# Full-precision attention-times-V product, with its operand buffers, semaphores and the setup copies of the weights rearranged

A Trainium2 kernel in raw Bass, reviewed for correctness before it was run.

## The reference

~~~python
import numpy as np
import jax
import jax.numpy as jnp
def _softmax(x, axis=-1):
    return jax.nn.softmax(x, axis=axis)
def _gelu(x):
    return jax.nn.gelu(x, approximate=True)
def _silu(x):
    return jax.nn.silu(x)
def _sigmoid(x):
    return jax.nn.sigmoid(x)
def _layernorm(x, axis=-1, eps=1e-05):
    m = jnp.mean(x, axis=axis, keepdims=True)
    v = jnp.var(x, axis=axis, keepdims=True)
    return (x - m) / jnp.sqrt(v + eps)
def _scatter_add(tgt, idx, src, axis=0):
    return tgt.at[idx].add(src)
def _segment_sum(src, seg, n):
    return jax.ops.segment_sum(src, seg, n)
kernel_name = 'mk_cond_seq_d1_seqx_r2_5cddd0'
def setup_inputs(seed: int=0):
    np.random.seed(seed)
    _w = jnp.asarray
    def _rec_inputs():
        import jax
        import jax.numpy as jnp
        _rk = jax.random.key(seed)
        x = 7.22e-05 + 1 * jax.random.normal(jax.random.fold_in(_rk, 1), (64, 128, 512), jnp.float32)
        _lenS = 128 - jax.random.randint(jax.random.fold_in(_rk, 7), (64,), 0, max(1, 128 // 4) + 1, jnp.int32)
        _lenS2 = 128 - jax.random.randint(jax.random.fold_in(_rk, 8), (64,), 0, max(1, 128 // 4) + 1, jnp.int32)
        cond_1024 = 0.0061147 + 1.02565 * jax.random.normal(jax.random.fold_in(_rk, 11), (64, 512), jnp.float32)
        return (x, cond_1024)
    x, cond_1024 = _rec_inputs()
    def _L0_cond_setup():
        import jax, jax.numpy as jnp
        import numpy as np
        DIM = 512
        MLP_RATIO = 4
        EPS = 1e-06
        def rmsnorm(x, w):
            return x * jax.lax.rsqrt(jnp.mean(x * x, axis=-1, keepdims=True) + EPS) * w
        def film(x, cond, w, b):
            ss = cond @ w + b
            scale, shift = jnp.split(ss, 2, axis=-1)
            return x * (1.0 + scale[:, None, :]) + shift[:, None, :]
        key = jax.random.key(seed)
        ks = jax.random.split(key, 16)
        B, N, D = (4, 1024, DIM)
        H = D * MLP_RATIO
        s = lambda fan_in: 1.0 / np.sqrt(fan_in)
        return {'x': jax.random.normal(ks[0], (B, N, D), jnp.float32), 'cond': jax.random.normal(ks[1], (B, D), jnp.float32), 'norm1_w': jnp.ones((D,), jnp.float32), 'film1_w': jax.random.normal(ks[2], (D, 2 * D), jnp.float32) * s(D), 'film1_b': jnp.zeros((2 * D,), jnp.float32), 'q_w': jax.random.normal(ks[3], (D, D), jnp.float32) * s(D), 'q_b': jnp.zeros((D,), jnp.float32), 'k_w': jax.random.normal(ks[4], (D, D), jnp.float32) * s(D), 'k_b': jnp.zeros((D,), jnp.float32), 'v_w': jax.random.normal(ks[5], (D, D), jnp.float32) * s(D), 'v_b': jnp.zeros((D,), jnp.float32), 'proj_w': jax.random.normal(ks[6], (D, D), jnp.float32) * s(D), 'proj_b': jnp.zeros((D,), jnp.float32), 'norm2_w': jnp.ones((D,), jnp.float32), 'film2_w': jax.random.normal(ks[7], (D, 2 * D), jnp.float32) * s(D), 'film2_b': jnp.zeros((2 * D,), jnp.float32), 'mlp_w1': jax.random.normal(ks[8], (D, H), jnp.float32) * s(D), 'mlp_b1': jnp.zeros((H,), jnp.float32), 'mlp_w2': jax.random.normal(ks[9], (H, D), jnp.float32) * s(H), 'mlp_b2': jnp.zeros((D,), jnp.float32)}
    _L0_cond_all = _L0_cond_setup()
    _L0_cond_in = {k: v for k, v in _L0_cond_all.items() if k in ('norm1_w', 'film1_w', 'film1_b', 'q_w', 'q_b', 'k_w', 'k_b', 'v_w', 'v_b', 'proj_w', 'proj_b', 'norm2_w', 'film2_w', 'film2_b', 'mlp_w1', 'mlp_b1', 'mlp_w2', 'mlp_b2')}
    del _L0_cond_all
    return {'x': x, 'cond_1024': cond_1024, 'L0_cond_norm1_w': _L0_cond_in['norm1_w'], 'L0_cond_film1_w': _L0_cond_in['film1_w'], 'L0_cond_film1_b': _L0_cond_in['film1_b'], 'L0_cond_q_w': _L0_cond_in['q_w'], 'L0_cond_q_b': _L0_cond_in['q_b'], 'L0_cond_k_w': _L0_cond_in['k_w'], 'L0_cond_k_b': _L0_cond_in['k_b'], 'L0_cond_v_w': _L0_cond_in['v_w'], 'L0_cond_v_b': _L0_cond_in['v_b'], 'L0_cond_proj_w': _L0_cond_in['proj_w'], 'L0_cond_proj_b': _L0_cond_in['proj_b'], 'L0_cond_norm2_w': _L0_cond_in['norm2_w'], 'L0_cond_film2_w': _L0_cond_in['film2_w'], 'L0_cond_film2_b': _L0_cond_in['film2_b'], 'L0_cond_mlp_w1': _L0_cond_in['mlp_w1'], 'L0_cond_mlp_b1': _L0_cond_in['mlp_b1'], 'L0_cond_mlp_w2': _L0_cond_in['mlp_w2'], 'L0_cond_mlp_b2': _L0_cond_in['mlp_b2']}
def reference(x, cond_1024, L0_cond_norm1_w, L0_cond_film1_w, L0_cond_film1_b, L0_cond_q_w, L0_cond_q_b, L0_cond_k_w, L0_cond_k_b, L0_cond_v_w, L0_cond_v_b, L0_cond_proj_w, L0_cond_proj_b, L0_cond_norm2_w, L0_cond_film2_w, L0_cond_film2_b, L0_cond_mlp_w1, L0_cond_mlp_b1, L0_cond_mlp_w2, L0_cond_mlp_b2):
    import jax
    import jax.numpy as jnp
    def _L0_cond_ref(x, cond, norm1_w, film1_w, film1_b, q_w, q_b, k_w, k_b, v_w, v_b, proj_w, proj_b, norm2_w, film2_w, film2_b, mlp_w1, mlp_b1, mlp_w2, mlp_b2):
        import jax, jax.numpy as jnp
        import numpy as np
        DIM = 512
        MLP_RATIO = 4
        EPS = 1e-06
        def rmsnorm(x, w):
            return x * jax.lax.rsqrt(jnp.mean(x * x, axis=-1, keepdims=True) + EPS) * w
        def film(x, cond, w, b):
            ss = cond @ w + b
            scale, shift = jnp.split(ss, 2, axis=-1)
            return x * (1.0 + scale[:, None, :]) + shift[:, None, :]
        B, N, D = x.shape
        x_in = x
        h = film(rmsnorm(x, norm1_w), cond, film1_w, film1_b)
        Q = h @ q_w + q_b
        K = h @ k_w + k_b
        V = h @ v_w + v_b
        scores = jnp.einsum('bnd,bmd->bnm', Q, K) * D ** (-0.5)
        attn = jax.nn.softmax(scores, axis=-1)
        out = jnp.einsum('bnm,bmd->bnd', attn, V)
        x = x_in + (out @ proj_w + proj_b)
        x_in = x
        h = film(rmsnorm(x, norm2_w), cond, film2_w, film2_b)
        h = jax.nn.gelu(h @ mlp_w1 + mlp_b1, approximate=False) @ mlp_w2 + mlp_b2
        return x_in + h
    x = _L0_cond_ref(x, cond_1024, L0_cond_norm1_w, L0_cond_film1_w, L0_cond_film1_b, L0_cond_q_w, L0_cond_q_b, L0_cond_k_w, L0_cond_k_b, L0_cond_v_w, L0_cond_v_b, L0_cond_proj_w, L0_cond_proj_b, L0_cond_norm2_w, L0_cond_film2_w, L0_cond_film2_b, L0_cond_mlp_w1, L0_cond_mlp_b1, L0_cond_mlp_w2, L0_cond_mlp_b2)
    return x
_drawn_inputs = setup_inputs
def setup_inputs(seed=0):
    import zlib
    import numpy as np
    out = dict(_drawn_inputs(seed))
    spreads = {'L0_cond_norm1_w': (1.0, 0.2),
     'L0_cond_film1_b': (0.0, 0.1),
     'L0_cond_q_b': (0.0, 0.1),
     'L0_cond_k_b': (0.0, 0.1),
     'L0_cond_v_b': (0.0, 0.1),
     'L0_cond_proj_b': (0.0, 0.1),
     'L0_cond_norm2_w': (1.0, 0.2),
     'L0_cond_film2_b': (0.0, 0.1),
     'L0_cond_mlp_b1': (0.0, 0.1),
     'L0_cond_mlp_b2': (0.0, 0.1)}
    factors = {}
    for name, (base, spread) in spreads.items():
        noise = np.random.default_rng([zlib.crc32(name.encode()), seed]).standard_normal(out[name].shape)
        drawn = base * np.exp(spread * noise) if base else spread * noise
        out[name] = jnp.asarray(drawn.astype(out[name].dtype))
    for name, factor in factors.items():
        out[name] = (out[name] * factor).astype(out[name].dtype)
    return out
~~~

## The kernel before

This version passed the check below.

Parts that the change does not touch are left out, as marked.

~~~python
from contextlib import ExitStack
import concourse.bass as bass
from concourse import mybir
F32 = mybir.dt.float32
F32R = mybir.dt.float32r
ACT = mybir.ActivationFunctionType
ALU = mybir.AluOpType
AX_X = mybir.AxisListType.X
P = 128
EPS = 1e-6
GB = 4
TOK = GB * P
WARM_UP = 10
STAGE = 2
BLK = 32
def column_map(KD, KH):
    at, out = 0, {}
    for name, n in (("n1", KD), ("f1b", 2 * KD), ("bq", KD), ("bk", KD), ("bv", KD),
                    ("n2", KD), ("f2b", 2 * KD), ("b1", KH)):
        out[name] = (at, at + n)
        at += n
    return out
def split3(hi_a, lo_a, hi_b, lo_b):
    return ((hi_a, hi_b), (hi_a, lo_b), (lo_a, hi_b))
def wait_used(engine, sem, uses):
    if not isinstance(uses, int) or uses > 0:
        engine.wait_ge(sem, uses)
def group_pairs(engine, pairs, body):
    for p in range(2):
# ... lines 30 to 35 left out
def cond_block_kernel(nc, x, xT, cols, rows, condT, wqT, wkT, wq, wk, wvT, wp, f1w, f2w, w1, w2, out, x2):
    B, N, D = x.shape
    H = w1.shape[1]
    KD, KH = D // P, H // P
    GROUPS = B // GB
    PAIRS = GROUPS // 2
    SCALE = float(D) ** -0.5
    assert P // BLK == KD and N == P and KD == GB and D == TOK and KH % 4 == 0
    cmap = column_map(KD, KH)
    with ExitStack() as ctx:
        def tensor(stack, name, shape, dt=F32):
            return stack.enter_context(nc.sbuf_tensor(name, shape, dt))
        def sem(name):
            return ctx.enter_context(nc.semaphore(name))
        def sems(name, n):
            return [sem(f"{name}{i}") for i in range(n)]
        def keep(name, shape, dt=F32):
            return tensor(ctx, name, shape, dt)
        vecs = keep("vecs", [P, cols.shape[1]])
        ident = keep("ident", [P, P])
# ... lines 56 to 62 left out
        coef = keep("coef", [P, 2 * KD, GB])
        h_hi = [keep(f"h_hi{p}", [P, KD, TOK], F32R) for p in range(2)]
        h_lo = [keep(f"h_lo{p}", [P, KD, TOK], F32R) for p in range(2)]
        with ExitStack() as early:
            xT_in = tensor(early, "xT_in", [P, KD, TOK])
        with ExitStack() as early:
            x_norm = [tensor(early, f"x_norm{r}", [P, D]) for r in range(2)]
            h_mlp = [tensor(early, f"h_mlp{r}", [P, KD, P]) for r in range(2)]
        x_row = keep("x_row", [P, D])
        blocks = keep("blocks", [P, D // BLK, 2, BLK])
        h_half = keep("h_half", [P, P // BLK, KD, 2, BLK])
        stage = [keep(f"stage{r}", [P, D]) for r in range(STAGE)]
        with ExitStack() as early:
            wqT_sb, wkT_sb, wvT_sb, wp_sb = (tensor(early, n, [P, KD, D]) for n in ("wqT", "wkT", "wvT", "wp"))
            f1w_sb, f2w_sb = (tensor(early, n, [P, KD, 2 * D]) for n in ("f1w", "f2w"))
        with ExitStack() as early:
            wqT_lo, wkT_lo, wvT_lo, wp_lo = (tensor(early, n, [P, KD, D], F32R)
                                             for n in ("wqT_lo", "wkT_lo", "wvT_lo", "wp_lo"))
        w1_hi, w1_lo = keep("w1_hi", [P, KD, H], F32R), keep("w1_lo", [P, KD, H], F32R)
        with ExitStack() as attn:
            def own(name, shape, dt=F32):
                return tensor(attn, name, shape, dt)
            qk_hi, qk_lo, vp_hi, vp_lo = (own(n, [P, KD, D], F32R) for n in ("qk_hi", "qk_lo", "vp_hi", "vp_lo"))
            film1 = own("film1", [P, 2 * KD, B])
            attn_bias = own("attn_bias", [P, D])
            wk_bq, wq_bk, bq_bk_terms = (own(n, [P, KD]) for n in ("wk_bq", "wq_bk", "bq_bk_terms"))
            bq_bk = own("bq_bk", [P, 1])
            h = own("h", [P, KD, TOK])
            key_bias = own("key_bias", [P, TOK])
            v_hi, v_lo = own("v_hi", [P, GB, D], F32R), own("v_lo", [P, GB, D], F32R)
            probs = own("probs", [P, GB, P])
            top, exp_bias, den, rden = (own(n, [P, GB]) for n in ("top", "exp_bias", "den", "rden"))
            pT_hi, pT_lo = own("pT_hi", [P, TOK], F32R), own("pT_lo", [P, TOK], F32R)
            with ExitStack() as early:
                condT_sb = tensor(early, "condT", [P, KD, B])
                row_hi, row_lo = (tensor(early, n, [P, D], F32R) for n in ("row_hi", "row_lo"))
                bp_wide = tensor(early, "bp_wide", [P, D])
                one_plus = tensor(early, "one_plus", [P, 2, KD])
            g = own("g", [P, KD, TOK])
        w2_hi, w2_lo = keep("w2_hi", [P, KH, D], F32R), keep("w2_lo", [P, KH, D], F32R)
        act_full = [keep(f"act_full{r}", [P, TOK]) for r in range(2)]
        act_hi = [keep(f"act_hi{r}", [P, TOK], F32R) for r in range(2)]
        act_lo = [keep(f"act_lo{r}", [P, TOK], F32R) for r in range(2)]
        def bank(name, shape):
            return ctx.enter_context(nc.psum_tensor(name, shape, F32))
        ring = [bank(f"ring{r}", [P, D]) for r in range(4)]
        turn = [bank(f"turn{r}", [P, KD, P]) for r in range(2)]
        score = bank("score", [P, GB, P])
        pT = bank("pT", [P, TOK])
        vec = score[:].rearrange("p b t -> p (b t)")
        film_ps = pT[:].rearrange("p (j b) -> p j b", j=2 * KD)
        hidden = [vec, pT[:]]
        loads = ("vecs", "condT", "f1w_shift", "f2w", "bp", "b2", "bq_row", "bk_row")
        loaded = {n: sem("loaded_" + n) for n in loads}
        qk_loaded = sems("qk_loaded", KD)
        f1w_loaded = sems("f1w_loaded", KD)
        wq_loaded, wk_loaded = sem("wq_loaded"), sem("wk_loaded")
        ident_zero, ident_done, const_done, warmed = (
            sem(n) for n in ("ident_zero", "ident_done", "const_done", "warmed"))
        row_added, row_hi_done, row_lo_done = (sem(n) for n in ("row_added", "row_hi_done", "row_lo_done"))
        prod_full, prod_hi, prod_lo = (sems(n, KD) for n in ("prod_full", "prod_hi", "prod_lo"))
        vec_done, row_full, row_read = (sem(n) for n in ("vec_done", "row_full", "row_read"))
        film_full, film_read, one_plus_done, bq_bk_done = (
            sem(n) for n in ("film_full", "film_read", "one_plus_done", "bq_bk_done"))
        wv_loaded = sems("wv_loaded", KD)
        weights_hi, weights_lo = sem("weights_hi"), sem("weights_lo")
        ones_r_done = sem("ones_r_done")
        xT_loaded, rstd_hi_done, rstd_lo_done, diag_done, spread, x_scaled, h_done = (
            sem(n) for n in ("xT_loaded", "rstd_hi_done", "rstd_lo_done", "diag_done", "spread", "x_scaled", "h_done"))
        h_last_done = sem("h_last_done")
        x_loaded, stored = ([sems(f"{n}{p}_", GB) for p in range(2)] for n in ("x_loaded", "stored"))
        summed, eps_added, rstd_done, normed, biased = (
            sem(n) for n in ("summed", "eps_added", "rstd_done", "normed", "biased"))
        turn_full, modulated = sems("turn_full", 2), sems("modulated", 2)
        transposed, moved = sem("transposed"), sem("moved")
        coef_ready, h_hi_done, h_lo_done = sem("coef_ready"), sem("h_hi_done"), sem("h_lo_done")
        ring_full, ring_read = sems("ring_full", 4), sems("ring_read", 4)
        key_bias_done, v_hi_done, scored, top_done, bias_done, exp_done = (
            sem(n) for n in ("key_bias_done", "v_hi_done", "scored", "top_done", "bias_done", "exp_done"))
        pT_full, pT_hi_done, pT_read, rden_done = (sem(n) for n in ("pT_full", "pT_hi_done", "pT_read", "rden_done"))
        piece_loaded, piece_hi, pieces_split = sems("piece_loaded", STAGE), sem("piece_hi"), sem("pieces_split")
        hidden_full, hidden_read = sems("hidden_full", 2), sems("hidden_read", 2)
        act_hi_done, act_lo_done, act_used = sems("act_hi_done", 2), sems("act_lo_done", 2), sems("act_used", 2)
        total_full, total_read = sems("total_full", GB), sems("total_read", GB)
        xT_chunks = xT.rearrange("(k p) n -> p k n", p=P)
        x_groups, x2_groups, out_groups = (a.rearrange("(g b) t d -> g t b d", b=GB) for a in (x, x2, out))
        def col(name):
            a, b = cmap[name]
            return vecs[:, a:b]
        def tokens(b):
            return slice(b * P, (b + 1) * P)
        wqT_hi, wkT_hi, wvT_hi, wp_hi = h_hi[1], h_lo[1], v_hi, v_lo
        wq_sb, wk_sb, bk_row, bq_row = wqT_sb, wkT_sb, stage[0], stage[1]
        row_terms = key_bias
        diag_hi, diag_lo = pT_hi, pT_lo
        square = turn[1][:].rearrange("p k t -> p (k t)")
        def before_mlp(n):
            return isinstance(n, int) and n == GROUPS - 1
        def piece(w_1, w_2, t):
            if t < KH:
                return w_1[:, :, t * P:(t + 1) * P]
            return w_2[:, t - KH, :].rearrange("p (a n) -> p a n", a=KD)
        def pool_low(n):
            return () if w1_pieces(n) else range(KD // 2)
        def stage_of(t):
            return stage[t % STAGE][:].rearrange("p (a n) -> p a n", a=KD)
        W1_AT = {n: range(c * KH // 4, (c + 1) * KH // 4) for c, n in enumerate((0, 1, GROUPS - 2, GROUPS - 1))}
        def w1_pieces(n):
            return W1_AT.get(n, ()) if isinstance(n, int) else ()
        SUM_AT, NORM_AT, FILM_AT, SPLIT_AT = 3, (4, 9), (8, 13), (9, 14)
        MOVES = (P // BLK) ** 2
        def h_mlp_of(n, b):
            if isinstance(n, int) and n == 0:
                return h_mlp[b % 2][:].rearrange("p k (t s) -> p k t s", s=BLK)
            return h_half[:, :, :, b % 2, :].rearrange("p t k s -> p k t s")
        def h_part(part, b):
            return part[:, :, tokens(b)].rearrange("p k (t s) -> p k t s", s=BLK)
        block = ctx.enter_context(nc.Block())
        @block.sync
        def _(sp):
# ... lines 183 to 186 left out
            def load_xT(n):
                sp.dma_start(xT_in[:], xT_chunks[:, :, bass.ds(TOK * n, TOK)]).then_inc(xT_loaded, 16)
            def load_piece(t):
                if t >= STAGE:
# ... lines 191 to 197 left out
            for j in range(KD):
                sp.dma_start(f1w_sb[:, :, tokens(j)], chunked(f1w)[:, :, tokens(j)]).then_inc(f1w_loaded[j], 16)
            for k in range(KD):
                sp.dma_start(wqT_sb[:, k, :], wqT[tokens(k), :]).then_inc(qk_loaded[k], 16)
                sp.dma_start(wkT_sb[:, k, :], wkT[tokens(k), :]).then_inc(qk_loaded[k], 16)
            sp.dma_start(vecs[:], cols).then_inc(loaded["vecs"], 16)
            sp.dma_start(f1w_sb[:, :, D:2 * D], chunked(f1w)[:, :, D:2 * D]).then_inc(loaded["f1w_shift"], 16)
            for k in range(KD):
                sp.dma_start(wvT_sb[:, k, :], wvT[tokens(k), :]).then_inc(wv_loaded[k], 16)
                sp.dma_start(wp_sb[:, k, :], wp[tokens(k), :]).then_inc(wv_loaded[k], 16)
            for b in range(GB):
                load(0, x_groups, 0, b)
# ... lines 210 to 219 left out
            def attention(n, p, i):
# ... lines 221 to 228 left out
                for b in range(GB):
                    sp.wait_ge(ring_read[b], 3 * n + 3)
                    sp.dma_start(x2_groups[n][:, b, :], x_in[p][:, b, :]).then_inc(stored[p][b], 16)
                if isinstance(i, int) and n == GROUPS - 1:
# ... lines 233 to 272 left out
        def _(pool):
# ... lines 274 to 291 left out
            def diagonals(m):
# ... lines 293 to 296 left out
                nc.gpsimd.tensor_tensor(rstd_lo[:], rstd[:], rstd_hi[:].bitcast(F32),
                                        ALU.subtract).then_inc(rstd_lo_done, 1)
                for part, diag in ((rstd_hi, diag_hi), (rstd_lo, diag_lo)):
                    if part is rstd_lo:
# ... lines 301 to 308 left out
            def split_piece(t):
# ... lines 310 to 312 left out
                nc.gpsimd.tensor_tensor(piece(w1_lo, w2_lo, t), stage_of(t), piece(w1_hi, w2_hi, t).bitcast(F32),
                                        ALU.subtract).then_inc(pieces_split, 1)
            def h_low(m, p, k):
                pool.wait_ge(h_hi_done, KD * m + k + 1)
                nc.gpsimd.tensor_tensor(h_lo[p][:, k, :], h[:, k, :], h_hi[p][:, k, :].bitcast(F32),
                                        ALU.subtract).then_inc(h_lo_done, 1)
            def attention(n, p, i):
                norm(n + 1)
# ... lines 321 to 330 left out
            def mlp(n, p, i):
                late = []
                if isinstance(n, int) and n == 0:
                    for b in range(GB):
                        pool.wait_ge(ring_read[b], 3 * GROUPS)
                    for t in range(KH, KH + KH // 2):
                        split_piece(t)
# ... lines 338 to 354 left out
        def _(pe):
            def product(bank_ap, steps, full):
                for t, (a, b) in enumerate(steps):
                    mm = pe.matmul(bank_ap, a, b, start=t == 0, stop=t == len(steps) - 1)
                if full is not None:
                    mm.then_inc(full, 1)
            def spread_rstd(m):
# ... lines 362 to 364 left out
                pe.matmul(rows_ps, ones_r[:], diag_hi[:], start=True, stop=False)
                pe.matmul(rows_ps, ones_r[:], diag_lo[:], start=False, stop=True).then_inc(spread, 1)
            def transpose_x(b):
                r = b % 2
# ... lines 369 to 376 left out
            def setup():
# ... lines 378 to 401 left out
                for k in range(KD):
                    if k == KD - 1:
                        pe.wait_ge(ones_r_done, 1)
                        spread_rstd(0)
                    weight_product(1, k, wvT_hi, wvT_lo, wp_hi, wp_lo)
                pe.wait_ge(row_hi_done, 1)
                pe.wait_ge(row_lo_done, 1)
                product(vec, [(ones_r[:], row_hi[:]), (ones_r[:], row_lo[:])], row_full)
                pe.wait_ge(loaded["f2w"], 16)
                pe.wait_ge(film_read, 2 * KD)
                for j in range(2 * KD):
                    film_product(f2w_sb, j)
            def g_product(n, p):
# ... lines 415 to 418 left out
                for j in range(KD):
                    if isinstance(n, int) and n == 0:
                        pe.wait_ge(prod_lo[j], 2)
                    wait_used(pe, ring_read[j], 3 * n)
                    for k in range(KD):
                        pe.matmul(ring[j][:], qk_hi[:, k, tokens(j)], h_hi[p][:, k, :], start=k == 0, stop=False)
                        pe.matmul(ring[j][:], qk_lo[:, k, tokens(j)], h_hi[p][:, k, :], start=False, stop=False)
                    pe.wait_ge(h_lo_done, GB * n + GB)
                    for k in range(KD):
                        mm = pe.matmul(ring[j][:], qk_hi[:, k, tokens(j)], h_lo[p][:, k, :],
                                       start=False, stop=k == KD - 1)
                    mm.then_inc(ring_full[j], 1)
            def v_product(n, p, b):
                pe.wait_ge(ring_read[b], 3 * n + 1)
                product(ring[b][:], [t for k in range(KD) for t in split3(
                    h_hi[p][:, k, tokens(b)], h_lo[p][:, k, tokens(b)], vp_hi[:, k, :], vp_lo[:, k, :])], ring_full[b])
            def scores(n):
                for j in range(KD):
                    pe.wait_ge(ring_read[j], 3 * n + 1)
                pe.wait_ge(key_bias_done, KD * n + KD)
                if isinstance(n, int) and n == 0:
                    pe.wait_ge(row_read, 1)
                    pe.wait_ge(ones_r_done, 1)
                wait_used(pe, exp_done, GB * n)
                for b in range(GB):
                    product(score[:, b, :],
                            [(g[:, k, tokens(b)], h[:, k, tokens(b)]) for k in range(KD)]
                            + [(key_bias[:, tokens(b)], ones_r[:].bitcast(F32))], scored if b == GB - 1 else None)
            def transpose_probs(n):
                pe.wait_ge(exp_done, GB * n + GB)
                if isinstance(n, int) and n == 0:
                    pe.wait_ge(film_read, 4 * KD)
                wait_used(pe, pT_read, n)
                for b in range(GB):
                    mm = pe.transpose(pT[:, tokens(b)], probs[:, b, :], ident[:])
                mm.then_inc(pT_full, 1)
            def output(n, b):
                pe.wait_ge(pT_read, n + 1)
                pe.wait_ge(ring_read[b], 3 * n + 2)
                product(ring[b][:], split3(pT_hi[:, tokens(b)], pT_lo[:, tokens(b)], v_hi[:, b, :], v_lo[:, b, :]),
                        ring_full[b])
            def attention(n, p, i):
                g_product(n, p)
                v_product(n, p, 0)
                scores(n)
                if not before_mlp(n):
                    spread_rstd(n + 1)
                v_product(n, p, 1)
                if before_mlp(n):
                    pe.wait_ge(x_scaled, KD * GROUPS)
                    transpose_x(0)
                    transpose_x(1)
                v_product(n, p, 2)
                if before_mlp(n):
                    transpose_x(2)
                    transpose_x(3)
                transpose_probs(n)
                v_product(n, p, 3)
                for b in range(GB):
                    output(n, b)
            def up(n, p, j):
                if j == 0:
                    pe.wait_ge(h_hi_done, GB * (GROUPS + n) + GB)
                    pe.wait_ge(h_lo_done, GB * (GROUPS + n) + GB)
                    if isinstance(n, int) and n == 0:
                        pe.wait_ge(exp_done, GB * GROUPS)
                        pe.wait_ge(pT_read, GROUPS)
                        pe.wait_ge(pieces_split, KH)
                wait_used(pe, hidden_read[j % 2], KH // 2 * n + j // 2)
                product(hidden[j % 2], [t for k in range(KD) for t in split3(
                    w1_hi[:, k, tokens(j)], w1_lo[:, k, tokens(j)], h_hi[p][:, k, :], h_lo[p][:, k, :])],
                    hidden_full[j % 2])
            def down(n, j):
# ... lines 492 to 495 left out
                if isinstance(n, int) and n == GROUPS - 1 and j == KH - 1:
                    pe.wait_ge(act_lo_done[r], use + 1)
                    for b in range(GB):
                        for t, (a, w) in enumerate(split3(act_hi[r][:, tokens(b)], act_lo[r][:, tokens(b)],
                                                          w2_hi[:, j, :], w2_lo[:, j, :])):
                            mm = pe.matmul(ring[b][:], a, w, start=False, stop=t == 2)
                        mm.then_inc(total_full[b], 1)
                    return
                for b in range(GB):
                    if j == 0:
                        wait_used(pe, total_read[b], n)
                    pe.matmul(ring[b][:], act_hi[r][:, tokens(b)], w2_hi[:, j, :], start=j == 0, stop=False)
                    pe.matmul(ring[b][:], act_hi[r][:, tokens(b)], w2_lo[:, j, :], start=False, stop=False)
                pe.wait_ge(act_lo_done[r], use + 1)
                for b in range(GB):
# ... lines 511 to 527 left out
        def _(act):
# ... lines 529 to 535 left out
            def modulate_last(m):
# ... lines 537 to 539 left out
                for b in range(GB):
                    last = nc.scalar.activation(h[:, k, tokens(b)], xT_in[:, k, tokens(b)], ACT.Identity,
                                                bias=coef[:, KD + k, b:b + 1], scale=coef[:, k, b:b + 1])
                last.then_inc(h_last_done, 1)
            def h_high(m, p, k):
                if k < KD - 1:
                    act.wait_ge(h_done, (KD - 1) * m + k + 1)
                else:
                    act.wait_ge(h_last_done, m + 1)
                nc.scalar.copy(h_hi[p][:, k, :], h[:, k, :]).then_inc(h_hi_done, 1)
            def h_high_mlp(n, p, b):
                act.wait_ge(modulated[b % 2], 2 * n + b // 2 + 1)
                nc.scalar.copy(h_part(h_hi[p], b), h_mlp_of(n, b)).then_inc(h_hi_done, 1)
            def modulate(n, b):
                act.wait_ge(coef_ready, GROUPS + n + 1)
                if isinstance(n, int) and n == 0:
                    act.wait_ge(turn_full[1], b // 2 + 1)
                    act.wait_ge(h_lo_done, GB * GROUPS + b - 1)
                    source = turn[1][:].rearrange("p k (t s) -> p k t s", s=BLK)
                else:
                    act.wait_ge(moved, 16 * MOVES * (2 * n - 2 + b // 2 + 1))
                    source = h_mlp_of(n, b)
                for k in range(KD):
                    last = nc.scalar.activation(h_mlp_of(n, b)[:, k], source[:, k], ACT.Identity,
                                                bias=coef[:, KD + k, b:b + 1], scale=coef[:, k, b:b + 1])
                last.then_inc(modulated[1], 1)
            def high_part(w, hi, c):
                act.wait_ge(prod_full[c], w + 1)
                nc.scalar.copy(hi[:, c, :], ring[c][:]).then_inc(prod_hi[c], 1)
            def v_high(n, b):
                act.wait_ge(ring_full[b], 3 * n + 2)
                nc.scalar.copy(v_hi[:, b, :], ring[b][:]).then_inc(v_hi_done, 1)
            def attention(n, p, i):
                for j in range(KD):
                    act.wait_ge(ring_full[j], 3 * n + 1)
                    nc.scalar.activation(g[:, j, :], ring[j][:], ACT.Identity,
                                         bias=wk_bq[:, j:j + 1]).then_inc(ring_read[j], 1)
                    if j >= 1:
                        sum_squares(n + 1, 1 - p, i + p, j - 1)
                sum_squares(n + 1, 1 - p, i + p, GB - 1)
                v_high(n, 0)
                act.wait_ge(bias_done, n + 1)
                for b in range(GB):
                    nc.scalar.activation(probs[:, b, :], score[:, b, :], ACT.Exp, bias=exp_bias[:, b:b + 1],
                                         scale=SCALE, accum_out=den[:, b:b + 1]).then_inc(exp_done, 1)
                v_high(n, 1)
                if before_mlp(n):
                    modulate(0, 1)
                    h_high_mlp(0, 1 - p, 0)
                    h_high_mlp(0, 1 - p, 1)
                    v_high(n, 2)
                    modulate(0, 3)
                else:
                    modulate_last(n + 1)
                    h_high(n + 1, 1 - p, 0)
                    h_high(n + 1, 1 - p, 1)
                    v_high(n, 2)
                act.wait_ge(pT_full, n + 1)
                nc.scalar.copy(pT_hi[:], pT[:]).then_inc(pT_hi_done, 1)
                if before_mlp(n):
                    h_high_mlp(0, 1 - p, 2)
                    v_high(n, 3)
                    h_high_mlp(0, 1 - p, 3)
                else:
                    h_high(n + 1, 1 - p, 2)
                    v_high(n, 3)
                    h_high(n + 1, 1 - p, 3)
            def gelu(n, j):
                r, use = j % 2, KH // 2 * n + j // 2
                act.wait_ge(hidden_full[r], use + 1)
                if r == 0:
                    wait_used(act, act_used[0], use)
                elif j == 1:
                    wait_used(act, total_full[GB - 1], n)
                else:
                    act.wait_ge(act_used[1], (KH // 2 - 1) * n + j // 2)
                b1 = col("b1")[:, j:j + 1]
                nc.scalar.activation(act_hi[r][:], hidden[r], ACT.Gelu, bias=b1).then_inc(act_hi_done[r], 1)
                nc.scalar.activation(act_full[r][:], hidden[r], ACT.Gelu, bias=b1).then_inc(hidden_read[r], 1)
            def mlp(n, p, i):
                last = isinstance(n, int) and n == GROUPS - 1
                if isinstance(n, int) and n == 0:
                    for b in range(GB):
                        act.wait_ge(ring_read[b], 3 * GROUPS)
                for j in range(KH):
                    gelu(n, j)
# ... lines 626 to 630 left out
                    if not last and j in SPLIT_AT:
                        for b in range(2):
                            h_high_mlp(n + 1, 1 - p, 2 * SPLIT_AT.index(j) + b)
            for w, part_loaded, pairs in ((0, qk_loaded, ((wqT_hi, wqT_sb), (wkT_hi, wkT_sb))),
                                          (1, wv_loaded, ((wvT_hi, wvT_sb), (wp_hi, wp_sb)))):
                for k in range(KD):
                    act.wait_ge(part_loaded[k], 32)
                    for hi, src in pairs:
                        nc.scalar.copy(hi[:, k, :], src[:, k, :]).then_inc(weights_hi, 1)
            for c in range(KD):
                high_part(0, qk_hi, c)
# ... lines 642 to 644 left out
            act.wait_ge(row_added, KD)
            nc.scalar.copy(row_hi[:], row_terms[:]).then_inc(row_hi_done, 1)
            modulate_last(0)
            for k in range(KD):
# ... lines 649 to 657 left out
        def _(dve):
# ... lines 659 to 671 left out
            def h_low_attn(m, p, k):
                dve.wait_ge(h_hi_done, KD * m + k + 1)
                dve.tensor_tensor(h_lo[p][:, k, :], h[:, k, :], h_hi[p][:, k, :].bitcast(F32),
                                  ALU.subtract).then_inc(h_lo_done, 1)
            def normalize(p, b):
                dve.wait_ge(rstd_done, GROUPS + 1)
# ... lines 678 to 707 left out
            def h_low(n, p, b):
                dve.wait_ge(h_hi_done, GB * (GROUPS + n) + b + 1)
                dve.tensor_tensor(h_part(h_lo[p], b), h_mlp_of(n, b), h_part(h_hi[p][:].bitcast(F32), b),
                                  ALU.subtract).then_inc(h_lo_done, 1)
            def low_part(w, hi, lo, c):
                dve.wait_ge(prod_hi[c], w + 1)
                dve.tensor_tensor(lo[:, c, :], ring[c][:], hi[:, c, :].bitcast(F32),
                                  ALU.subtract).then_inc(prod_lo[c], 1)
            def film_coefs(f, film, bias, norm_w):
                dve.wait_ge(film_full, f + 1)
# ... lines 718 to 722 left out
            def weights_low(w, k, a_sb, a_hi, a_lo, b_sb, b_hi, b_lo):
                dve.wait_ge(weights_hi, 2 * (KD * w + k) + 2)
                for src, hi, lo in ((a_sb, a_hi, a_lo), (b_sb, b_hi, b_lo)):
                    dve.tensor_tensor(lo[:, k, :], src[:, k, :], hi[:, k, :].bitcast(F32),
                                      ALU.subtract).then_inc(weights_lo, 1)
            def add_row_terms(k):
                dve.wait_ge(wv_loaded[k], 32)
# ... lines 730 to 740 left out
            def setup():
                for k in range(KD):
                    weights_low(0, k, wqT_sb, wqT_hi, wqT_lo, wkT_sb, wkT_hi, wkT_lo)
                dve.wait_ge(loaded["vecs"], 16)
                dve.tensor_tensor_reduce(bq_bk_terms[:], col("bq"), col("bk"), 1.0, 0.0, ALU.mult, ALU.add,
# ... lines 746 to 748 left out
                for k in range(KD):
# ... lines 750 to 752 left out
                    add_row_terms(k)
                    weights_low(1, k, wvT_sb, wvT_hi, wvT_lo, wp_sb, wp_hi, wp_lo)
                dve.wait_ge(one_plus_done, 2)
                film_coefs(0, film1, "f1b", "n1")
                dve.wait_ge(film_read, 2 * KD)
                take_coef(0, film1, 0)
                dve.wait_ge(row_hi_done, 1)
                dve.tensor_tensor(row_lo[:], row_terms[:], row_hi[:].bitcast(F32), ALU.subtract).then_inc(row_lo_done, 1)
                for k in range(KD):
                    scale_x(0, k)
# ... lines 763 to 772 left out
                dve.wait_ge(loaded["bp"], 16)
                dve.tensor_tensor(attn_bias[:], vec, bp_wide[:], ALU.add).then_inc(row_read, 1)
                dve.wait_ge(loaded["bk_row"], 16)
                dve.wait_ge(wq_loaded, 16)
                row_sums(wq_sb, bk_row, wq_bk)
                film_coefs(1, film2, "f2b", "n2")
                dve.wait_ge(vec_done, 2 * KD)
                dve.wait_ge(bq_bk_done, 1)
                key_terms(0)
            def key_terms(m):
                dve.wait_ge(h_done, (KD - 1) * m + KD - 1)
                dve.wait_ge(h_last_done, m + 1)
                dve.tensor_scalar(key_bias[:], h[:, 0, :], wq_bk[:, 0:1], bq_bk[:], ALU.mult,
                                  ALU.add).then_inc(key_bias_done, 1)
                for k in range(1, KD):
                    dve.wait_ge(key_bias_done, KD * m + k)
                    dve.scalar_tensor_tensor(key_bias[:], h[:, k, :], wq_bk[:, k:k + 1], key_bias[:],
                                             ALU.mult, ALU.add).then_inc(key_bias_done, 1)
            def v_low(n, b):
                dve.wait_ge(v_hi_done, GB * n + b + 1)
                dve.tensor_tensor(v_lo[:, b, :], ring[b][:], v_hi[:, b, :].bitcast(F32),
                                  ALU.subtract).then_inc(ring_read[b], 1)
            def attention(n, p, i):
                q = 1 - p
                to_mlp = before_mlp(n)
                if to_mlp:
                    normalize(q, 0)
                    normalize(q, 1)
                v_low(n, 0)
                dve.wait_ge(scored, n + 1)
                dve.tensor_reduce(top[:], score[:], AX_X, ALU.max).then_inc(top_done, 1)
                dve.wait_ge(top_done, n + 1)
                dve.tensor_scalar(exp_bias[:], top[:], -SCALE, None, ALU.mult).then_inc(bias_done, 1)
                if to_mlp:
                    take_coef(GROUPS, film2, 0)
                else:
                    take_coef(n + 1, film1, n + 1)
                if to_mlp:
                    normalize(q, 2)
                    modulate(0, 0)
                    normalize(q, 3)
                    v_low(n, 1)
                    h_low(0, q, 0)
                else:
                    for k in range(KD):
                        scale_x(n + 1, k)
                    for k in range(KD - 1):
                        modulate_attn(n + 1, k)
                if to_mlp:
                    dve.wait_ge(exp_done, GB * n + GB)
                    dve.reciprocal(rden[:], den[:]).then_inc(rden_done, 1)
                    h_low(0, q, 1)
                    modulate(0, 2)
                dve.wait_ge(pT_hi_done, n + 1)
                dve.tensor_tensor(pT_lo[:], pT[:], pT_hi[:].bitcast(F32), ALU.subtract).then_inc(pT_read, 1)
                if not to_mlp:
                    v_low(n, 1)
                    dve.wait_ge(exp_done, GB * n + GB)
                    dve.reciprocal(rden[:], den[:]).then_inc(rden_done, 1)
                v_low(n, 2)
                if to_mlp:
                    h_low(0, q, 2)
                else:
                    if not pool_low(n):
                        h_low_attn(n + 1, q, 0)
                v_low(n, 3)
                dve.wait_ge(rden_done, n + 1)
                dve.wait_ge(biased, n + 1)
                for b in range(GB):
                    if b == 1:
                        if to_mlp:
                            h_low(0, q, 3)
                        else:
                            for k in range(1, KD):
                                if k not in pool_low(n):
                                    h_low_attn(n + 1, q, k)
                    dve.wait_ge(ring_full[b], 3 * n + 3)
                    dve.scalar_tensor_tensor(x_in[p][:, b, :], ring[b][:], rden[:, b:b + 1], x_in[p][:, b, :],
                                             ALU.mult, ALU.add).then_inc(ring_read[b], 1)
                if not to_mlp:
                    key_terms(n + 1)
            def mlp(n, p, i):
                q = 1 - p
                last = isinstance(n, int) and n == GROUPS - 1
                for j in range(KH):
                    r, use = j % 2, KH // 2 * n + j // 2
                    dve.wait_ge(hidden_read[r], use + 1)
                    dve.tensor_tensor(act_lo[r][:], act_full[r][:], act_hi[r][:].bitcast(F32),
                                      ALU.subtract).then_inc(act_lo_done[r], 1)
                    if last:
                        continue
# ... lines 864 to 874 left out
                for b in range(GB):
                    dve.wait_ge(total_full[b], n + 1)
                    dve.tensor_tensor(x_in[p][:, b, :], ring[b][:], x_in[p][:, b, :], ALU.add).then_inc(total_read[b], 1)
            setup()
            group_pairs(dve, PAIRS, attention)
            group_pairs(dve, PAIRS, mlp)
def kernel(**inputs):
    import numpy as np
    import concourse.bacc as bacc
    from concourse.bass_utils import run_bass_kernel_spmd
    def get(name):
# ... lines 886 to 906 left out
    args = [nc.dram_tensor(k, v.shape, mybir.dt.from_np(v.dtype), kind="ExternalInput").ap()
            for k, v in arrays.items()]
    shape = arrays["x_dram"].shape
    out = nc.dram_tensor("out_dram", shape, F32, kind="ExternalOutput").ap()
    x2 = nc.dram_tensor("x2_scratch", shape, F32, kind="Internal").ap()
# ... lines 912 to 915 left out
~~~

## The change

The product of the attention probabilities with V is computed as one plain fp32 matmul per batch element, instead of three float32r products over high and low halves. ScalarE then evacuates V and the transposed probabilities once each, into `v` and `pT_sb`, and VectorE loses four `v_low` passes and one `pT_lo` pass per group. The high parts of `wvT` and `wp` used to borrow `v_hi` and `v_lo`. They now get short-lived tensors laid over memory needed only later, and the rstd diagonals get buffers of their own.

~~~diff
--- before.py
+++ after.py
@@ -88,19 +88,24 @@
             wk_bq, wq_bk, bq_bk_terms = (own(n, [P, KD]) for n in ("wk_bq", "wq_bk", "bq_bk_terms"))
             bq_bk = own("bq_bk", [P, 1])
             h = own("h", [P, KD, TOK])
             key_bias = own("key_bias", [P, TOK])
-            v_hi, v_lo = own("v_hi", [P, GB, D], F32R), own("v_lo", [P, GB, D], F32R)
+            with ExitStack() as early:
+                wvT_hi = tensor(early, "wvT_hi", [P, KD, D], F32R)
+            v = own("v", [P, GB, D])
             probs = own("probs", [P, GB, P])
             top, exp_bias, den, rden = (own(n, [P, GB]) for n in ("top", "exp_bias", "den", "rden"))
-            pT_hi, pT_lo = own("pT_hi", [P, TOK], F32R), own("pT_lo", [P, TOK], F32R)
+            pT_sb = own("pT_sb", [P, TOK])
+            diag_hi, diag_lo = own("diag_hi", [P, TOK], F32R), own("diag_lo", [P, TOK], F32R)
             with ExitStack() as early:
                 condT_sb = tensor(early, "condT", [P, KD, B])
                 row_hi, row_lo = (tensor(early, n, [P, D], F32R) for n in ("row_hi", "row_lo"))
                 bp_wide = tensor(early, "bp_wide", [P, D])
                 one_plus = tensor(early, "one_plus", [P, 2, KD])
             g = own("g", [P, KD, TOK])
         w2_hi, w2_lo = keep("w2_hi", [P, KH, D], F32R), keep("w2_lo", [P, KH, D], F32R)
+        with ExitStack() as early:
+            wp_hi = tensor(early, "wp_hi", [P, KD, D], F32R)
         act_full = [keep(f"act_full{r}", [P, TOK]) for r in range(2)]
         act_hi = [keep(f"act_hi{r}", [P, TOK], F32R) for r in range(2)]
         act_lo = [keep(f"act_lo{r}", [P, TOK], F32R) for r in range(2)]
         def bank(name, shape):
@@ -136,11 +141,11 @@
         turn_full, modulated = sems("turn_full", 2), sems("modulated", 2)
         transposed, moved = sem("transposed"), sem("moved")
         coef_ready, h_hi_done, h_lo_done = sem("coef_ready"), sem("h_hi_done"), sem("h_lo_done")
         ring_full, ring_read = sems("ring_full", 4), sems("ring_read", 4)
-        key_bias_done, v_hi_done, scored, top_done, bias_done, exp_done = (
-            sem(n) for n in ("key_bias_done", "v_hi_done", "scored", "top_done", "bias_done", "exp_done"))
-        pT_full, pT_hi_done, pT_read, rden_done = (sem(n) for n in ("pT_full", "pT_hi_done", "pT_read", "rden_done"))
+        key_bias_done, scored, top_done, bias_done, exp_done = (
+            sem(n) for n in ("key_bias_done", "scored", "top_done", "bias_done", "exp_done"))
+        pT_full, pT_read, rden_done = (sem(n) for n in ("pT_full", "pT_read", "rden_done"))
         piece_loaded, piece_hi, pieces_split = sems("piece_loaded", STAGE), sem("piece_hi"), sem("pieces_split")
         hidden_full, hidden_read = sems("hidden_full", 2), sems("hidden_read", 2)
         act_hi_done, act_lo_done, act_used = sems("act_hi_done", 2), sems("act_lo_done", 2), sems("act_used", 2)
         total_full, total_read = sems("total_full", GB), sems("total_read", GB)
@@ -150,12 +155,11 @@
             a, b = cmap[name]
             return vecs[:, a:b]
         def tokens(b):
             return slice(b * P, (b + 1) * P)
-        wqT_hi, wkT_hi, wvT_hi, wp_hi = h_hi[1], h_lo[1], v_hi, v_lo
+        wqT_hi, wkT_hi = h_hi[1], h_lo[1]
         wq_sb, wk_sb, bk_row, bq_row = wqT_sb, wkT_sb, stage[0], stage[1]
         row_terms = key_bias
-        diag_hi, diag_lo = pT_hi, pT_lo
         square = turn[1][:].rearrange("p k t -> p (k t)")
         def before_mlp(n):
             return isinstance(n, int) and n == GROUPS - 1
         def piece(w_1, w_2, t):
@@ -454,10 +458,9 @@
                 mm.then_inc(pT_full, 1)
             def output(n, b):
                 pe.wait_ge(pT_read, n + 1)
                 pe.wait_ge(ring_read[b], 3 * n + 2)
-                product(ring[b][:], split3(pT_hi[:, tokens(b)], pT_lo[:, tokens(b)], v_hi[:, b, :], v_lo[:, b, :]),
-                        ring_full[b])
+                product(ring[b][:], [(pT_sb[:, tokens(b)], v[:, b, :])], ring_full[b])
             def attention(n, p, i):
                 g_product(n, p)
                 v_product(n, p, 0)
                 scores(n)
@@ -565,45 +568,45 @@
                 last.then_inc(modulated[1], 1)
             def high_part(w, hi, c):
                 act.wait_ge(prod_full[c], w + 1)
                 nc.scalar.copy(hi[:, c, :], ring[c][:]).then_inc(prod_hi[c], 1)
-            def v_high(n, b):
+            def keep_v(n, b):
                 act.wait_ge(ring_full[b], 3 * n + 2)
-                nc.scalar.copy(v_hi[:, b, :], ring[b][:]).then_inc(v_hi_done, 1)
+                nc.scalar.copy(v[:, b, :], ring[b][:]).then_inc(ring_read[b], 1)
             def attention(n, p, i):
                 for j in range(KD):
                     act.wait_ge(ring_full[j], 3 * n + 1)
                     nc.scalar.activation(g[:, j, :], ring[j][:], ACT.Identity,
                                          bias=wk_bq[:, j:j + 1]).then_inc(ring_read[j], 1)
                     if j >= 1:
                         sum_squares(n + 1, 1 - p, i + p, j - 1)
                 sum_squares(n + 1, 1 - p, i + p, GB - 1)
-                v_high(n, 0)
+                keep_v(n, 0)
                 act.wait_ge(bias_done, n + 1)
                 for b in range(GB):
                     nc.scalar.activation(probs[:, b, :], score[:, b, :], ACT.Exp, bias=exp_bias[:, b:b + 1],
                                          scale=SCALE, accum_out=den[:, b:b + 1]).then_inc(exp_done, 1)
-                v_high(n, 1)
+                keep_v(n, 1)
                 if before_mlp(n):
                     modulate(0, 1)
                     h_high_mlp(0, 1 - p, 0)
                     h_high_mlp(0, 1 - p, 1)
-                    v_high(n, 2)
+                    keep_v(n, 2)
                     modulate(0, 3)
                 else:
                     modulate_last(n + 1)
                     h_high(n + 1, 1 - p, 0)
                     h_high(n + 1, 1 - p, 1)
-                    v_high(n, 2)
+                    keep_v(n, 2)
                 act.wait_ge(pT_full, n + 1)
-                nc.scalar.copy(pT_hi[:], pT[:]).then_inc(pT_hi_done, 1)
+                nc.scalar.copy(pT_sb[:], pT[:]).then_inc(pT_read, 1)
                 if before_mlp(n):
                     h_high_mlp(0, 1 - p, 2)
-                    v_high(n, 3)
+                    keep_v(n, 3)
                     h_high_mlp(0, 1 - p, 3)
                 else:
                     h_high(n + 1, 1 - p, 2)
-                    v_high(n, 3)
+                    keep_v(n, 3)
                     h_high(n + 1, 1 - p, 3)
             def gelu(n, j):
                 r, use = j % 2, KH // 2 * n + j // 2
                 act.wait_ge(hidden_full[r], use + 1)
@@ -787,19 +790,14 @@
                 for k in range(1, KD):
                     dve.wait_ge(key_bias_done, KD * m + k)
                     dve.scalar_tensor_tensor(key_bias[:], h[:, k, :], wq_bk[:, k:k + 1], key_bias[:],
                                              ALU.mult, ALU.add).then_inc(key_bias_done, 1)
-            def v_low(n, b):
-                dve.wait_ge(v_hi_done, GB * n + b + 1)
-                dve.tensor_tensor(v_lo[:, b, :], ring[b][:], v_hi[:, b, :].bitcast(F32),
-                                  ALU.subtract).then_inc(ring_read[b], 1)
             def attention(n, p, i):
                 q = 1 - p
                 to_mlp = before_mlp(n)
                 if to_mlp:
                     normalize(q, 0)
                     normalize(q, 1)
-                v_low(n, 0)
                 dve.wait_ge(scored, n + 1)
                 dve.tensor_reduce(top[:], score[:], AX_X, ALU.max).then_inc(top_done, 1)
                 dve.wait_ge(top_done, n + 1)
                 dve.tensor_scalar(exp_bias[:], top[:], -SCALE, None, ALU.mult).then_inc(bias_done, 1)
@@ -810,9 +808,8 @@
                 if to_mlp:
                     normalize(q, 2)
                     modulate(0, 0)
                     normalize(q, 3)
-                    v_low(n, 1)
                     h_low(0, q, 0)
                 else:
                     for k in range(KD):
                         scale_x(n + 1, k)
@@ -822,21 +819,16 @@
                     dve.wait_ge(exp_done, GB * n + GB)
                     dve.reciprocal(rden[:], den[:]).then_inc(rden_done, 1)
                     h_low(0, q, 1)
                     modulate(0, 2)
-                dve.wait_ge(pT_hi_done, n + 1)
-                dve.tensor_tensor(pT_lo[:], pT[:], pT_hi[:].bitcast(F32), ALU.subtract).then_inc(pT_read, 1)
                 if not to_mlp:
-                    v_low(n, 1)
                     dve.wait_ge(exp_done, GB * n + GB)
                     dve.reciprocal(rden[:], den[:]).then_inc(rden_done, 1)
-                v_low(n, 2)
                 if to_mlp:
                     h_low(0, q, 2)
                 else:
                     if not pool_low(n):
                         h_low_attn(n + 1, q, 0)
-                v_low(n, 3)
                 dve.wait_ge(rden_done, n + 1)
                 dve.wait_ge(biased, n + 1)
                 for b in range(GB):
                     if b == 1:
~~~

## The check

The check is the build for the chip, then a run in the instruction-level simulator with its race detector on. The run must end, and the outputs must be finite and agree with the reference within bounds. The ways it can end:

A. it passes
B. a data race: two accesses to the same memory (SBUF, PSUM or DRAM) that nothing orders, a PSUM bank conflict among them
C. a semaphore race: a wait that different increments can meet, or an increment or clear that is not ordered with a wait and can change what the wait sees
D. deadlock or hang: instructions wait on each other for ever, whether the build finds the cycle, the simulator stops, or the run times out
E. NaN or inf turns up in an output or on the way
F. wrong values: finite, but they differ from the reference by more than the check allows
G. a read of memory that was never written or still holds another tile's data, or an access out of bounds
H. the build refuses the kernel: no space, an operand or instruction that the hardware rules do not allow, or a check of the builder such as low-precision accumulation
I. the chip stops the program with an error

## The review, before the run

**SBUF overlays (most risk).** Tensors opened in an `early` stack give their bytes to whatever is allocated next, so each new alias needs an ordering. The offsets below are bytes per partition from `qk_hi`, with KD=4, D=512, B=64 and KH=16. Padding of the small tensors would move them by a few hundred bytes at most.

- The four weight products end at 32768, `film1` at 34816, `attn_bias` at 36864 and the small columns at about 36916.
- `h` ends at 45108, `key_bias` at 47156, `wvT_hi`/`v` at 55348, `probs` at 57396 and the [P, GB] columns at 57460.
- `pT_sb` ends at 59508, `diag_hi` at 61556 and `diag_lo` at 63604.
- The early group follows: `condT` 63604–64628, `row_hi` –66676, `row_lo` –68724, `bp_wide` –70772, `one_plus` –70804. `g` lies over the same bytes, 63604–71796.
- After `attn` closes, `w2_hi` and `w2_lo` fill 0–65536. The new `wp_hi` takes 65536–73728.

So `wp_hi` lies under `act_full`/`act_hi`, as intended. It also lies over most of `row_hi`, all of `row_lo`, `bp_wide` and `one_plus`, and most of `g`.

`g` is safe: its first write waits on `ring_full`, which PE raises after every setup product. The other four are live during setup, together with `wp_hi`:

- `one_plus` falls in `wp_hi[:, 2, :]`, around columns 285–292. ScalarE writes that row after only `act.wait_ge(part_loaded[k], 32)`. The writer of `one_plus` is in omitted lines, but VectorE waits `one_plus_done` and uses it in `film_coefs(0, ...)`, right after the loop that reads `wp_hi`. No visible wait orders the two writes. If `one_plus` comes first, it is also overwritten before use.
- `bp_wide` covers parts of `wp_hi[:, 1]` and `wp_hi[:, 2]`. It is filled by a setup DMA that previously had a fresh buffer and nothing to wait for. Its reader waits only `loaded["bp"]`.
- `row_hi` covers about 285 columns of `wp_hi[:, 0]`. ScalarE writes it after `act.wait_ge(row_added, KD)`, a VectorE count. reads `wp_hi[:, 0]` in `weight_product(1, 0, ...)`, and `row_added` says nothing about that read.
- `row_lo`, written by VectorE after `row_hi_done`, covers the end of row 0 and part of row 1, again with no PE completion in view.

Before the change `wp_hi` was `v_lo`, disjoint from all four. The placement of `wp_hi` deserves the least trust.

**`wvT_hi` under `v`: safe.** It is the same alias as the old `v_hi`. `keep_v` waits `ring_full[b] >= 3n+2`, behind all setup products in PE order.

**`v` and `pT_sb` reuse: safe.** ScalarE writes `v[:, b]` after `ring_full[b] >= 3n+2`, and `pT_sb` after `pT_full >= n+1`. PE reaches both after `output(n-1, ·)`. `output` waits `pT_read >= n+1` and `ring_read[b] >= 3n+2`, so it reads both buffers after they are written.

**Counts: safe.** `ring_read[b]` still rises three times per group: the `g` evacuation, `keep_v` and the final VectorE add. Each step depends causally on the previous one. `pT_read` rises once per group, now from ScalarE. `v_hi_done` and `pT_hi_done` have no visible user left.

**Deadlock: none found.** Each `keep_v` stands where `v_high` stood, and PE needs fewer VectorE steps than before.

**PSUM: safe.** In the attention groups, ring banks pass PE to ScalarE (VectorE for the output product) to PE through `ring_full`/`ring_read`. In the attention groups the `pT` bank now has only ScalarE as reader.

**Diagonals: safe in the visible code.** They no longer share bytes with `pT_hi` and `pT_lo`, so aliasing constraints only loosen.

**MLP overlay: safe.** `w2` and `act_*` first writes wait `ring_read[b] >= 3 * GROUPS`.

**Space and types: safe.** The old attention region peaked at about 77940 bytes. The new peak is 77824 (`w2` plus `act_*`). An fp32×fp32 product is already used in `scores`.

**Numerics: safe in themselves.** One fp32 product replaces a three-term split.

The Trainium skill's architecture overview says engines run independently and only semaphores order them. The setup overlaps above have none in view, so the race detector should object before any value comparison.

Chances: A 7%, B 82%, C 1%, D 1%, E 1%, F 5%, G 1%, H 2%, I 0%.

Forecast: B

## The result

The version failed with a data race.

~~~text
RaceCondition: Single-core race (core 0)
WRITE(wp_hi) without proper synchronization with prior op WRITE(bp_wide) that updates loaded_bp to 16, but this WRITE only waited on loaded_bp >= 0. The prior op is SDMA packets on HWDGE queue of SP (qSPDynamicHW) engines 0,1,2,3,4,5,6,7,8,9,10,11,12,13,14,15 (#28 on engine 0).
Prior Instruction I-80 :  SP DMACopy out=[dt.float32@bp_wide_set:[[512, 128], [1, 512]]] in=[dt.float32@rows_dram_set:[[0, 128], [1, 512]]] queue=qSPDynamicHW mode=Copy oob_is_err=True cce_op=AluOpType.bypass single_packet=False ant_dge_precooked=True  update:S[loaded_bp]+=16
Current Instruction I-5024 : ACT TensorCopy out=[dt.float32r@wp_hi_set+512:[[2048, 128], [1, 512]]] in=[dt.float32@wp_set+512:[[2048, 128], [1, 512]]]  update:S[weights_hi]++1
~~~

## The repair

A later version passed the same check. Against the failing version:

~~~diff
--- before.py
+++ after.py
@@ -84,33 +84,32 @@
                 return tensor(attn, name, shape, dt)
             qk_hi, qk_lo, vp_hi, vp_lo = (own(n, [P, KD, D], F32R) for n in ("qk_hi", "qk_lo", "vp_hi", "vp_lo"))
             film1 = own("film1", [P, 2 * KD, B])
             attn_bias = own("attn_bias", [P, D])
             wk_bq, wq_bk, bq_bk_terms = (own(n, [P, KD]) for n in ("wk_bq", "wq_bk", "bq_bk_terms"))
             bq_bk = own("bq_bk", [P, 1])
             h = own("h", [P, KD, TOK])
             key_bias = own("key_bias", [P, TOK])
             with ExitStack() as early:
-                wvT_hi = tensor(early, "wvT_hi", [P, KD, D], F32R)
-            v = own("v", [P, GB, D])
+                wvT_hi, wp_hi = (tensor(early, n, [P, KD, D], F32R) for n in ("wvT_hi", "wp_hi"))
+            v, g = own("v", [P, GB, D]), own("g", [P, KD, TOK])
             probs = own("probs", [P, GB, P])
             top, exp_bias, den, rden = (own(n, [P, GB]) for n in ("top", "exp_bias", "den", "rden"))
+            with ExitStack() as early:
+                row_lo = tensor(early, "row_lo", [P, D], F32R)
             pT_sb = own("pT_sb", [P, TOK])
             diag_hi, diag_lo = own("diag_hi", [P, TOK], F32R), own("diag_lo", [P, TOK], F32R)
             with ExitStack() as early:
                 condT_sb = tensor(early, "condT", [P, KD, B])
-                row_hi, row_lo = (tensor(early, n, [P, D], F32R) for n in ("row_hi", "row_lo"))
+                row_hi = tensor(early, "row_hi", [P, D], F32R)
                 bp_wide = tensor(early, "bp_wide", [P, D])
                 one_plus = tensor(early, "one_plus", [P, 2, KD])
-            g = own("g", [P, KD, TOK])
         w2_hi, w2_lo = keep("w2_hi", [P, KH, D], F32R), keep("w2_lo", [P, KH, D], F32R)
-        with ExitStack() as early:
-            wp_hi = tensor(early, "wp_hi", [P, KD, D], F32R)
         act_full = [keep(f"act_full{r}", [P, TOK]) for r in range(2)]
         act_hi = [keep(f"act_hi{r}", [P, TOK], F32R) for r in range(2)]
         act_lo = [keep(f"act_lo{r}", [P, TOK], F32R) for r in range(2)]
         def bank(name, shape):
             return ctx.enter_context(nc.psum_tensor(name, shape, F32))
         ring = [bank(f"ring{r}", [P, D]) for r in range(4)]
         turn = [bank(f"turn{r}", [P, KD, P]) for r in range(2)]
         score = bank("score", [P, GB, P])
         pT = bank("pT", [P, TOK])
~~~

## Which parts matter

Each of these was run through the same check:

- only the part of the repair at lines 93 to 97 (from `wvT_hi = tensor(early, "wvT_hi", [P, KD, D], F32R)`) of the failing version: was refused by the build ("ValueError: Tensor name 'row_lo' already used (TensorDebugInfo(tensor_name='row_lo', format='NC', shape=VecI64([128, 512]))) /   line 906, in kernel: cond_block_kernel(nc, *args, out, x2) /   line 103, in cond_block_kernel: row_hi, row_lo = (tensor(early, n, [P, D], F32R) for n in ("row_hi", "row_lo"))")

## Why

**The fault.** The change placed `wp_hi` with these lines, after `attn` has closed and its bytes are free again:

`with ExitStack() as early:`
`wp_hi = tensor(early, "wp_hi", [P, KD, D], F32R)`

Count bytes per partition from `qk_hi`, ignoring padding. `w2_hi` and `w2_lo` fill 0–65536, so `wp_hi` takes 65536–73728. Inside `attn`, the early group follows `diag_lo`: `condT` 63604–64628, `row_hi` to 66676, `row_lo` to 68724, `bp_wide` to 70772, `one_plus` to 70804. All of them are setup tensors, and `wp_hi` is one too. An overlay needs its two tenants to live at different times, and these do not.

**The message.** The current instruction writes `wp_hi_set+512`, which is row k = 1 because D = 512. That row is 67584–69632 and meets `bp_wide` at 68724–69632, columns 285–511. Row 0 ends at 67584, below `bp_wide`, so row 1 is the first `wp_hi` row that can clash with it. This agrees with the report.

The earlier writer is the SP DMA into `bp_wide`, which signals `loaded_bp`. The last wait before ScalarE's copy is `act.wait_ge(part_loaded[k], 32)`, that is `wv_loaded[1]`. Nothing on ScalarE before this copy waits for `loaded["bp"]`, hence "only waited on loaded_bp >= 0". That both DMAs are issued from SP does not help here, because `wv_loaded[1]` is raised by loads that SP issues before the one into `bp_wide`, and says nothing of that later DMA.

Before the change, `wp_hi` was `v_lo`, disjoint from the early group.

**The repair.** `wvT_hi, wp_hi = (tensor(early, n, ...))` together with `v, g = own(...), own(...)` is, by the byte count, the cure. The two setup copies occupy 47156–63540, and `v` and `g`, of the same size, lie over exactly those bytes. The first writes to both come from ScalarE after `ring_full`, which PE raises after its setup products. Deleting `own("g", ...)` at its old place and the old `wp_hi` block belongs to the same move. `wp_hi` then shares no bytes with `bp_wide`, `row_hi`, `row_lo` or `one_plus`. The conflict is removed and not hidden, since no wait or check was touched.

`g` no longer covers the early group. By the same count `condT`, `row_hi`, `bp_wide` and `one_plus` lie at 71796–76948, under the MLP's `act_hi` and `act_lo`. The MLP's first writes come after the attention groups.

Moving `row_lo` under `pT_sb` is not needed for the reported pair. It looks like a saving of 2 KiB. Without it the early group would end near 78996, above the 77824 where `act_lo` ends. Whether that would still fit is not run. The new overlay is ordered: PE reads `row_lo` in the setup product into `vec`, and ScalarE writes `pT_sb` only after `pT_full`.

The partial run does not separate these moves. It kept the old declaration of `row_lo`, and the build refused the duplicate name before any simulation.

**Not settled.** The detector named one pair. By the offsets `row_hi`, `row_lo` and `one_plus` also overlapped `wp_hi`, but no run reports them. Moving only `wp_hi` and `g`, with `row_lo` left where it was, is not run. The arithmetic change (one fp32 product, `keep_v`, `pT_sb`) had nothing to do with the fault: the repair leaves it alone and passes.

## On a chip

It would likely do harm on a chip. VectorE reads `bp_wide` only after its `weights_low(1, ...)` loop has waited for every `wp_hi` copy, so if the DMA lands first, part of `attn_bias` is built from `wp` values, and if it lands later, it can overwrite `wp_hi` before PE or VectorE reads it. A landing after those reads would do no harm through this pair. This rests on the code and on the Trainium skill's DMA page, which says that the ordering a kernel author has over a DMA's data is its completion semaphore; no chip run is shown.

## The review in hindsight

The review was right, and the step that decided it was laying out byte offsets across the closing of `attn`. That put `wp_hi` at 65536–73728, over tensors of the inner early group, although the declarations stand in different stacks. It then asked of each overlap whether both tenants are live in setup. It named `bp_wide` with rows 1 and 2 of `wp_hi`; the tool stopped at row 1.

One remark is incomplete. "Its reader waits only `loaded["bp"]`" overlooks that VectorE reaches that reader after the `weights_low(1, ...)` loop, which waits for all `wp_hi` copies. The read is therefore ordered after the `wp_hi` writes. The unordered pair that the tool reports is the DMA write against ScalarE's write. This strengthens the verdict: when the DMA lands first, the clobbered bias is certain to be read.

## What to carry to other kernels

When a change moves a temporary to a new place in a stack of overlaid allocations, compute its byte range and list every tensor that had those bytes, including those of inner scopes already closed. For each, check that one tenant's last access is ordered before the other's first write. A DMA into a buffer that used to be fresh may carry no wait. A new tenant that waits for the DMA's semaphore alone can still destroy the data before its readers have it, so order the new tenant after those readers, or the DMA after the tenant's last access, or place one of them elsewhere. Placing a setup tensor under one written only after setup can give that order through waits that already exist; check that they cover every access to the setup tensor.
